# A change to a kernel

A Trainium2 kernel in Tile. Each change is traced through the code before it is run; then its result is given, and at the end why.

## The inputs

From the reference program:

~~~python
kernel_name = 'mk_adj_ffn_d4_adj_256_4dbff5'
~~~

The reference program's inputs, by name, type and shape:

~~~text
x: float32 [2708, 256]
adj: int32 [2708, 2708]
L0_gnn_Wq: float32 [128, 256]
L0_gnn_Wk: float32 [128, 256]
L0_ffn_W_fx: float32 [512, 256]
L0_ffn_b_fx: float32 [512]
L0_ffn_W_x: float32 [512, 256]
L0_ffn_b_x: float32 [512]
L0_ffn_W_slice: float32 [64, 64]
L0_ffn_b_slice: float32 [64]
L0_ffn_temperature: float32 [1, 8, 1, 1]
L0_ffn_hy_in_w: float32 [1168, 512]
L0_ffn_hy_conv_w: float32 [640, 3]
L0_ffn_hy_conv_b: float32 [640]
L0_ffn_hy_dt_bias: float32 [8]
L0_ffn_hy_A_log: float32 [8]
L0_ffn_hy_D: float32 [8]
L0_ffn_hy_fcD_w: float32 [8, 512]
L0_ffn_hy_norm_w: float32 [512]
L0_ffn_hy_out_w: float32 [512, 512]
L0_ffn_out_w: float32 [256, 512]
L0_ffn_out_b: float32 [256]
L1_gnn_W: float32 [256, 256]
L1_gnn_a1: float32 [64]
L1_gnn_a2: float32 [64]
L1_ffn_W1: float32 [256, 1024]
L1_ffn_b1: float32 [1024]
L1_ffn_Wg: float32 [1024, 8]
L1_ffn_bg: float32 [8]
L1_ffn_Wd: float32 [8, 1024, 256]
L1_ffn_bd: float32 [8, 256]
L2_gnn_W_w: float32 [256, 256]
L2_gnn_W_b: float32 [256]
L2_gnn_a: float32 [512, 1]
L2_ffn_ln1_w: float32 [256]
L2_ffn_ln2_w: float32 [256]
L2_ffn_wq: float32 [256, 256]
L2_ffn_wk: float32 [128, 256]
L2_ffn_wv: float32 [128, 256]
L2_ffn_wo: float32 [256, 256]
L2_ffn_router_w: float32 [8, 256]
L2_ffn_w1: float32 [8, 682, 256]
L2_ffn_w2: float32 [8, 256, 682]
L2_ffn_w3: float32 [8, 682, 256]
L3_gnn_W: float32 [256, 256]
L3_gnn_a: float32 [512, 1]
L3_ffn_weight: float32 [256, 256]
L3_ffn_bias: float32 [256]
~~~

## The kernel

This version passes the check below. Parts that the changes do not touch are left out, as marked.

~~~python
from contextlib import ExitStack, contextmanager, nullcontext
import concourse.bass as bass
import concourse.tile as tile
from concourse import mybir
from concourse._compat import with_exitstack
from concourse.masks import make_identity, make_lower_triangular, make_upper_triangular
F32 = mybir.dt.float32
I32 = mybir.dt.int32
U8 = mybir.dt.uint8
AF = mybir.ActivationFunctionType
ALU = mybir.AluOpType
AX = mybir.AxisListType
PSUM = bass.MemoryType.PSUM
P = 128
N = 2708
D = 256
NT = (N + P - 1) // P
LAST = NT - 1
SPARE = 32
LN_EPS = 1e-5
SLOPE = 0.2
# ... lines 22 to 24 left out
def rows(t):
    return min(P, N - t * P)
# ... lines 27 to 30 left out
def tiles_of(start, length):
    return range(start // P, (start + length + P - 1) // P)
class Net:
    def __init__(self, tc, ctx, a):
        self.tc, self.nc, self.a = tc, tc.nc, a
        nc = tc.nc
        const = ctx.enter_context(tc.tile_pool(name="const", bufs=1))
        self.const = const
        self.ident = const.tile([P, P], F32, name="ident")
        make_identity(nc, self.ident)
        self.ones = const.tile([P, P], F32, name="ones")
        nc.vector.memset(self.ones, 1.0)
        self.ln_eps = self.value(LN_EPS, "ln_eps")
        self.minus_one = self.value(-1.0, "minus_one")
        self.X = const.tile([P, NT, D], F32, name="X")
# ... lines 46 to 53 left out
        self.stats = ctx.enter_context(tc.tile_pool(name="stats", bufs=2))
    def tail_sums(self, pool, work, et, V):
        nc = self.nc
        ps = pool.tile([P, D + 1], F32, name="acc")
# ... lines 58 to 62 left out
        ps = pool.tile([P, D + 1], F32, name="acc")
# ... lines 64 to 69 left out
    def load_rows(self, pool, ap, n, name, parts=P, engine=None):
# ... lines 71 to 73 left out
    def load_weight(self, pool, ap, name, engine=None):
# ... lines 75 to 78 left out
    def ln_stats(self):
        ln = Stats(self)
        for t0 in range(0, NT, 4):
            ln.sums(t0, min(t0 + 4, NT))
            ln.roots(t0, min(t0 + 4, NT))
        self.var = ln.mv[:, :, 1]
        return ln.mean, ln.rstd
    def normed(self, out, t, ln):
        mean, rstd = ln
        r = rows(t)
        return self.nc.vector.tensor_scalar(
            out[:r], self.X[:r, t, :], mean[:r, t : t + 1], rstd[:r, t : t + 1], ALU.subtract, ALU.mult
        )
    def transposed(self, psum, src, r, tag="tp"):
        ps = psum.tile([P, 2, P], F32, name="tp", tag=tag)
        for c in range(2):
            self.nc.tensor.transpose(ps[:, c, :r], src[:r, c * P : (c + 1) * P], self.ident[:r, :r])
        return ps
    def matmul_k(self, out, lhsT, rhs, first=True, last=True):
        n = lhsT.shape[1]
        for c in range(n):
            self.nc.tensor.matmul(out, lhsT[:, c, :], rhs[:, c, :], start=first and c == 0, stop=last and c == n - 1)
class Stats:
    def __init__(self, net):
        self.net = net
        self.mv = net.stats.tile([P, NT, 2], F32, name="mv")
        self.sd = net.stats.tile([P, NT], F32, name="sd")
        self.rstd = net.stats.tile([P, NT], F32, name="rstd")
        self.mean = self.mv[:, :, 0]
    def sums(self, t0, t1, root=True):
        net, nc = self.net, self.net.nc
        g = slice(t0, t1)
        if t1 == NT:
            nc.vector.memset(self.mv[:, g, :], 1.0)
        for t in range(t0, t1):
            r = rows(t)
            st = net.stats.tile([P, 6], F32, name="bnst")
            nc.vector.bn_stats(st[:r], net.X[:r, t, :])
            last = nc.vector.bn_aggr(self.mv[:r, t, :], st[:r])
        if root:
            self.root = nc.scalar.activation(self.sd[:, g], self.mv[:, g, 1], AF.Sqrt, bias=net.ln_eps)
        return last
    def roots(self, t0, t1):
        return self.net.nc.vector.reciprocal(self.rstd[:, t0:t1], self.sd[:, t0:t1])
    def newton(self, pool, t0, t1):
        return inverse_root(self.net, pool, self.mv[:, t0:t1, 1], 1.0, LN_EPS, "nr", self.rstd[:, t0:t1])
def cosine_gnn(net, ctx, kept, x_in):
    nc, tc, a, X = net.nc, net.tc, net.a, net.X
    net.mask = ctx.enter_context(tc.tile_pool(name="mask", bufs=1)).tile([P, NT, N], U8, name="mask")
    nc.gpsimd.memset(net.mask[:, LAST, :], 0)
    with ExitStack() as ctx:
        big = ctx.enter_context(tc.tile_pool(name="g0big", bufs=1))
        rawp = ctx.enter_context(tc.tile_pool(name="g0raw", bufs=4))
        rowp = ctx.enter_context(tc.tile_pool(name="g0row", bufs=3))
# ... lines 133 to 140 left out
        for t0, t1, engine in ((0, 8, nc.sync), (8, 16, nc.scalar), (16, NT - 1, nc.sync)):
# ... lines 142 to 151 left out
        def columns(i0, iw):
            for g in groups:
                t0, n, r = g[0], len(g), rows(g[0])
# ... lines 155 to 162 left out
        def load_rows_of(i):
            row = rowp.tile([P, N], I32, name="row")
# ... lines 165 to 171 left out
        ln = net.ln_stats()
        with tc.tile_pool(name="g0p", bufs=2, space=PSUM) as psum, tc.tile_pool(name="g0w", bufs=3) as work:
            pairs = [range(t, t + 2) for t in range(0, NT - 2, 2)] + [range(NT - 2, NT - 1), range(NT - 1, NT)]
            held = {}
            def project(g):
                n, r = len(g), rows(g[0])
                ps = psum.tile([P, 2, 2, P], F32, name="tp")
                for k, t in enumerate(g):
                    net.normed(F[:, t, :D], t, ln)
                    for c in range(2):
                        nc.tensor.transpose(ps[:, k, c, :r], F[:r, t, c * P : (c + 1) * P], net.ident[:r, :r])
                ft = work.tile([P, 2, 2, P], F32, name="ft")
                nc.scalar.copy(ft[:, :n, :, :r], ps[:, :n, :, :r])
                pq = psum.tile([P, 2, 2, P], F32, name="pq")
                for k in range(n):
                    net.matmul_k(pq[:r, k].rearrange("p a b -> p (a b)"), ft[:, k, :, :r], w)
                held[g] = pq
            def normalise(g):
                n, r, t0 = len(g), rows(g[0]), g[0]
# ... lines 191 to 215 left out
        work = ctx.enter_context(tc.tile_pool(name="g0work", bufs=3))
# ... lines 217 to 265 left out
def inverse_root(net, pool, v, scale, eps, name, out=None):
# ... lines 267 to 275 left out
    for _ in range(3):
# ... lines 277 to 280 left out
def slice_logits(net, pool):
    nc, tc, a = net.nc, net.tc, net.a
    H, G, HC = 8, 64, 512
    wf = pool.tile([P, 2, HC], F32, name="wf")
    bf = pool.tile([P, HC], F32, name="bf")
    with tc.tile_pool(name="s_f", bufs=1) as fp, tc.tile_pool(name="s_fp", bufs=1, space=PSUM) as psum:
# ... lines 287 to 317 left out
def slice_ffn(net, wf, bf, early):
    nc, tc, a, X = net.nc, net.tc, net.a, net.X
    H, G, HC, L, CONV, NS = 8, 64, 512, 64, 640, 64
    with ExitStack() as ctx:
        big = ctx.enter_context(tc.tile_pool(name="s_big", bufs=1))
# ... lines 323 to 326 left out
        with ExitStack() as c2:
# ... lines 328 to 334 left out
            ln = net.ln_stats()
            with tc.tile_pool(name="s_t", bufs=3) as work, tc.tile_pool(
                name="s_tp", bufs=1, space=PSUM
            ) as psum, tc.tile_pool(name="s_z", bufs=1, space=PSUM) as pz:
                zacc = [pz.tile([P, D + 1], F32, name=f"z{m}") for m in range(4)]
                fs, pls, sws = {}, {}, {}
                def logits(t):
# ... lines 342 to 346 left out
                    ft = work.tile([P, 2, P], F32, name="ft")
                    nc.scalar.copy(ft[:, :, :r], ps[:, :, :r])
                    pl = pls[t] = psum.tile([P, HC], F32, name="pl", bufs=2)
                    net.matmul_k(pl[:r], ft[:, :, :r], wf)
                def softmax(t):
                    r = rows(t)
                    pl = pls.pop(t)
# ... lines 354 to 357 left out
                    nc.vector.tensor_reduce(m8[:r, 0, :], sw3, AX.X, ALU.max)
                    nc.vector.tensor_tensor(sw3, sw3, m8[:r, 0, :].unsqueeze(2).to_broadcast([r, H, G]), ALU.subtract)
                    nc.scalar.activation(sw[:r], sw[:r], AF.Exp)
                    nc.vector.tensor_reduce(m8[:r, 1, :], sw3, AX.X, ALU.add)
                    nc.vector.reciprocal(m8[:r, 1, :], m8[:r, 1, :])
                    nc.vector.tensor_tensor(sw3, sw3, m8[:r, 1, :].unsqueeze(2).to_broadcast([r, H, G]), ALU.mult)
                def products(t):
                    r = rows(t)
                    f, sw = fs.pop(t), sws.pop(t)
                    pt = psum.tile([P, 4, P], F32, name="pt")
                    for m in range(4):
                        nc.tensor.transpose(pt[:, m, :r], sw[:r, m * P : (m + 1) * P], net.ident[:r, :r])
                    for m in range(4):
                        nc.tensor.matmul(zacc[m], sw[:r, m * P : (m + 1) * P], f[:r], start=t == 0, stop=t == NT - 1)
                    nc.scalar.copy(swt[:, :, span(t)], pt[:, :, :r])
# ... lines 373 to 387 left out
        with tc.tile_pool(name="s_op", bufs=3, space=PSUM) as psum:
# ... lines 389 to 393 left out
def hydra(net, wp, zs, wfx, bfx, hyin, hyout, outw, mix):
    nc, tc, a = net.nc, net.tc, net.a
    H, L, HC = 8, 64, 512
    ident = net.ident
    with tc.tile_pool(name="h_w", bufs=1) as w, tc.tile_pool(name="h_p", bufs=3, space=PSUM) as psum:
        def transposes(src, n, name):
            ps = psum.tile([P, n, L], F32, name="hp", tag="hp")
            for m in range(n):
                nc.tensor.transpose(ps[:, m, :], src[:, m * P : (m + 1) * P], ident[:L, :L])
            t = w.tile([P, n, L], F32, name=name)
            nc.scalar.copy(t, ps)
# ... lines 405 to 407 left out
        for c in range(2):
            ps = psum.tile([P, HC], F32, name="hp", tag="hp")
            for m in range(4):
                nc.tensor.transpose(ps[:, m * P : (m + 1) * P], zs[:, m, c * P : (c + 1) * P], ident)
            nc.scalar.copy(zt[:, c, :], ps)
        ps = psum.tile([1, HC], F32, name="hp", tag="hp")
        for m in range(4):
            nc.tensor.transpose(ps[:, m * P : (m + 1) * P], zs[:, m, D : D + 1], ident)
        nc.scalar.copy(ztr, ps)
        ps = psum.tile([L, HC], F32, name="hp", tag="hp")
        for h in range(H):
            hs = slice(h * L, (h + 1) * L)
# ... lines 420 to 422 left out
        nc.scalar.copy(u, ps)
# ... lines 424 to 432 left out
        nc.vector.tensor_tensor(dt, pdt, dtb.unsqueeze(1).to_broadcast([L, 2, H]), ALU.add)
        def conv(n, parts, offset, name):
            cw = w.tile([parts, n, 3], F32, name=f"cw{name}")
            nc.gpsimd.dma_start(
                cw, a["conv_w"][offset : offset + n * parts].rearrange("(n p) k -> p n k", p=parts)
            )
            cb = w.tile([parts, n], F32, name=f"cb{name}")
            nc.gpsimd.dma_start(cb, a["conv_b"][offset : offset + n * parts].rearrange("(n p) -> p n", p=parts))
            ps = psum.tile([parts, n, L], F32, name="hp", tag="hp")
            for m in range(n):
                o = HC + offset + m * parts
                net.matmul_k(ps[:, m, :], hyin[:, :, o : o + parts], ut)
            pad = w.tile([parts, n, L + 2], F32, name=f"pad{name}")
            nc.vector.memset(pad, 0.0)
            nc.scalar.copy(pad[:, :, 2:], ps)
            y = w.tile([parts, n, L], F32, name=f"y{name}")
            for m in range(n):
                nc.vector.tensor_scalar(
                    y[:, m, :], pad[:, m, 0:L], cw[:, m, 0:1], cb[:, m : m + 1], ALU.mult, ALU.add
                )
                for k in (1, 2):
                    nc.vector.scalar_tensor_tensor(
                        y[:, m, :], pad[:, m, k : k + L], cw[:, m, k : k + 1], y[:, m, :], ALU.mult, ALU.add
# ... lines 456 to 460 left out
        ps = psum.tile([L, HC], F32, name="hp", tag="hp")
        for m in range(4):
            nc.tensor.transpose(ps[:, m * P : (m + 1) * P], xt[:, m, :], ident)
        xr = w.tile([L, HC], F32, name="xr")
        nc.scalar.copy(xr, ps)
        e = w.tile([L, 2, H], F32, name="e")
        nc.vector.scalar_tensor_tensor(e, dt, -1.0, dt, ALU.mult, ALU.max)
        nc.scalar.activation(e, e, AF.Exp, scale=-1.0)
# ... lines 469 to 473 left out
        same = w.tile([L, 2, H], F32, name="same")
# ... lines 475 to 482 left out
        nc.scalar.activation(alog, alog, AF.Exp)
        la = w.tile([L, 2, H], F32, name="la")
        nc.vector.scalar_tensor_tensor(
            la, dt, -1.0, alog.unsqueeze(1).to_broadcast([L, 2, H]), ALU.mult, ALU.mult
# ... lines 487 to 502 left out
        for way in range(2):
            ps = psum.tile([L, H, L], F32, name="hp", tag="hp")
            for h in range(H):
                col = la[:, way, h : h + 1].to_broadcast([L, L])
# ... lines 507 to 514 left out
            nc.scalar.activation(k, k, AF.Exp)
            gm = w.tile([L, L], F32, name=f"gm{way}")
            nc.vector.tensor_tensor(gm, g, lower if way else upper, ALU.mult)
            nc.vector.tensor_tensor(k, k, gm.unsqueeze(1).to_broadcast([L, H, L]), ALU.mult)
            nc.vector.tensor_tensor(k, k, dt[:, way, :].unsqueeze(2).to_broadcast([L, H, L]), ALU.mult)
# ... lines 520 to 531 left out
        nc.vector.tensor_tensor(
            y.rearrange("p (h c) -> p h c", c=L),
            xr.rearrange("p (h c) -> p h c", c=L),
            fc.unsqueeze(2).to_broadcast([L, H, L]),
            ALU.mult,
        )
        py = psum.tile([L, HC], F32, name="hp", tag="hp")
        for h in range(H):
            hs = slice(h * L, (h + 1) * L)
# ... lines 541 to 546 left out
        nc.vector.tensor_reduce(ss, sq, AX.X, ALU.add)
        nc.scalar.activation(ss, ss, AF.Sqrt, bias=net.ln_eps[:L], scale=1.0 / HC)
# ... lines 549 to 556 left out
        nc.scalar.copy(ot, po)
        for h in range(H):
            b = slice(h % 2 * L, h % 2 * L + L)
            pm = psum.tile([P, D], F32, name="hp", tag="hp")
            nc.tensor.matmul(pm[b], ot[b, h // 2, :], outw[b, h // 2, :], start=True, stop=True)
            nc.scalar.copy(mix[b, h // 2, :], pm[b])
def fold_scores(net, pool, w, av, heads, width, name, out=None):
    nc = net.nc
    if out is None:
        out = pool.tile([P, 2, heads], F32, name=f"{name}o")
    tmp = pool.tile([P, heads, width], F32, name=f"{name}t")
    for c in range(2):
        nc.vector.tensor_tensor(
            tmp, w[:, c, : heads * width].rearrange("p (h d) -> p h d", d=width), av, ALU.mult
        )
        nc.vector.tensor_reduce(out[:, c, :], tmp, AX.X, ALU.add)
    return out
def gat_pairs(net, e, j, i0, iw, big_p, ratio):
    nc = net.nc
    v = e[:, :iw]
    i = slice(i0, i0 + iw)
    nc.scalar.activation(v, big_p[:, i], AF.Relu, bias=net.minus_one, scale=ratio)
    return nc.vector.scalar_tensor_tensor(v, v, 1.0, net.mask[:, j, i], ALU.add, ALU.mult)
def gat_heads(net, keep):
    nc, tc, a, X = net.nc, net.tc, net.a, net.X
    H, DH = 4, 64
    cols = chunks(512)
    Q = len(cols) // 2
    parts_of = (cols[:Q], cols[Q:])
    o = keep.tile([P, len(cols), 4 * P], F32, name="o")
    rds = [keep.tile([P, 4, 4, Q], F32, name=f"rd{p}") for p in range(2)]
    def add(p, n, psum, tag):
        i0, iw = cols[n]
        its = tiles_of(i0, iw)
        pt = psum.tile([P, 4, P], F32, name="aux", tag=tag)
        for c, i in enumerate(its):
            r = rows(i)
            nc.tensor.transpose(pt[:r, c, :], o[:, n, c * P : c * P + r], net.ident)
        y = o[:, n, :].rearrange("p (c k d) -> p c k d", c=4, k=2)
        for c0, c1, r in whole_and_rest(its):
            d = rds[p].rearrange("p c (k b) q -> p c k b q", b=2)[:r, c0:c1, :, n % 2, n // 2]
            nc.vector.tensor_tensor(
                y[:r, c0:c1],
                pt[:r, c0:c1, :].rearrange("p c (k d) -> p c k d", d=DH),
                d.unsqueeze(3).to_broadcast([r, c1 - c0, 2, DH]),
                ALU.mult,
            )
            xs = X[:r, its[0] + c0 : its[0] + c1, p * 2 * DH : (p + 1) * 2 * DH]
            last = nc.vector.tensor_tensor(xs, xs, y[:r, c0:c1].rearrange("p c k d -> p c (k d)"), ALU.add)
        return last
# ... lines 607 to 613 stand in the diff
        nc.gpsimd.memset(low, 0.0)
        nc.gpsimd.memset(low[SPARE : SPARE + 1, LAST, :, Q - 1], 1.0)
        nc.vector.memset(V[:, LAST], 0.0)
        nc.vector.memset(ratio[:, LAST], 0.0)
        nc.gpsimd.memset(zero, 0.0)
        with ExitStack() as c1:
            one = c1.enter_context(tc.tile_pool(name="g1one", bufs=1))
# ... lines 621 to 671 stand in the diff
                    ps[one_row, : H * DH], fsum[:, c : c + 1], w[:, c, : H * DH], start=c == 0, stop=c == 1
                )
# ... lines 674 to 680 stand in the diff
        wide = ctx.enter_context(tc.tile_pool(name="g1wide", bufs=2))
        small = ctx.enter_context(tc.tile_pool(name="g1small", bufs=2))
        pacc = ctx.enter_context(tc.tile_pool(name="g1acc", bufs=1, space=PSUM))
        pden = ctx.enter_context(tc.tile_pool(name="g1den", bufs=1, space=PSUM))
        paux = ctx.enter_context(tc.tile_pool(name="g1aux", bufs=1, space=PSUM))
        order = ctx.enter_context(ExitStack())
        order.enter_context(tc.manual_schedule(engines={mybir.EngineType.PE}))
        for p in range(2):
            heads = (2 * p, 2 * p + 1)
            acc = [pacc.tile([P, 512], F32, name=f"acc{n}", tag=f"acc{n}") for n in range(len(cols))]
            den = pden.tile([P, 512], F32, name="den")
            def values(e, j):
                for n, (i0, iw) in enumerate(cols):
                    for k, h in enumerate(heads):
                        half = slice(k * DH, (k + 1) * DH)
                        nc.tensor.matmul(
                            acc[n][half, :iw], V[:, j, h, :], e[n][:, k, :iw], start=j == 0, stop=j == NT - 1
                        )
            def weights(e, j):
                for q in range(Q):
                    for k, h in enumerate(heads):
                        for half in range(2):
                            n = 2 * q + half
                            iw = cols[n][1]
                            g = (2 * k + half) * 32
                            nc.tensor.matmul(
                                den[g : g + Q, :iw],
                                low[:, j, h, Q - 1 - q : 2 * Q - 1 - q],
                                e[n][:, k, :iw],
                                start=False,
                                stop=j == NT - 1 and q == Q - 1,
                                skip_group_check=True,
                            )
            nc.tensor.matmul(den, zero, big_p[0:1, 0, :512], start=True, stop=False, skip_group_check=True)
            for j in range(NT):
                e = []
                for c, part in enumerate(parts_of):
                    i0, iw = part[0][0], sum(w for _, w in part)
                    both = wide.tile([P, 2, iw], F32, name=f"e{c}")
                    for k, h in enumerate(heads):
                        gat_pairs(net, both[:, k, :], j, i0, iw, big_p[:, h, :], ratio[:, j, h : h + 1])
                    e += [both[:, :, m0 - i0 : m0 - i0 + mw] for m0, mw in part]
                for step in (values, weights) if j % 2 == 0 else (weights, values):
                    step(e, j)
                if p and j < len(cols):
                    add(0, j, paux, "aux")
            ds = small.tile([P, 512], F32, name="ds", bufs=1)
            nc.vector.tensor_copy(ds, den)
            pt = paux.tile([P, 4, P], F32, name="aux")
            for c in range(4):
                nc.tensor.transpose(pt[:, c, :], ds[:, c * P : (c + 1) * P], net.ident)
# ... lines 732 to 736 left out
            for n, (i0, iw) in enumerate(cols):
                (nc.vector.tensor_copy if n % 2 else nc.scalar.copy)(o[:, n, :iw], acc[n][:, :iw])
        order.close()
    return lambda n, psum, tag: add(1, n, psum, tag)
def first_max(nc, pool, p, rev, shape, r, name):
    mx = pool.tile([P, shape[0]], F32, name=f"{name}m")
    nc.vector.tensor_reduce(mx[:r], p, AX.X, ALU.max)
    oh = pool.tile([P, *shape], F32, name=f"{name}o")
    nc.vector.tensor_tensor(oh[:r], p, mx[:r].unsqueeze(2).to_broadcast([r, *shape]), ALU.is_equal)
    nc.vector.tensor_tensor(oh[:r], oh[:r], rev[:r].unsqueeze(1).to_broadcast([r, *shape]), ALU.mult)
    kx = pool.tile([P, shape[0]], F32, name=f"{name}k")
    nc.vector.tensor_reduce(kx[:r], oh[:r], AX.X, ALU.max)
    nc.vector.tensor_tensor(oh[:r], oh[:r], kx[:r].unsqueeze(2).to_broadcast([r, *shape]), ALU.is_equal)
    return oh, mx
def softmax8(nc, pool, p, n, r, name):
    m = pool.tile([P, n], F32, name=f"{name}x")
    b = m[:r].unsqueeze(2).to_broadcast([r, n, 8])
    nc.vector.tensor_reduce(m[:r], p, AX.X, ALU.max)
    nc.vector.tensor_tensor(p, p, b, ALU.subtract)
    nc.scalar.activation(p, p, AF.Exp)
    nc.vector.tensor_reduce(m[:r], p, AX.X, ALU.add)
    nc.vector.reciprocal(m[:r], m[:r])
    nc.vector.tensor_tensor(p, p, b, ALU.mult)
def top1_ffn(net, ctx):
    nc, tc, a, X = net.nc, net.tc, net.a, net.X
    E, HID = 8, 1024
    KC = HID // P
    with ExitStack() as inner:
        held = ExitStack()
        add = gat_heads(net, held.enter_context(tc.tile_pool(name="g1keep", bufs=1, side="right")))
        big = ctx.enter_context(tc.tile_pool(name="f1big", bufs=1))
# ... lines 768 to 772 left out
        for g in range(4):
            nc.vector.tensor_copy(add4[g * 32 : (g + 1) * 32], net.ident[g * 32 : (g + 1) * 32, g * 32 : g * 32 + E])
# ... lines 775 to 778 left out
        stats = Stats(net)
        ln = stats.mean, stats.rstd
# ... lines 781 to 785 left out
        ) as rp, tc.tile_pool(name="f1work", bufs=2) as work:
            w1 = work.tile([P, 2, HID], F32, name="w1", bufs=1)
            nc.gpsimd.dma_start(w1, a["f1_w1"].rearrange("(c p) m -> p c m", p=P))
            def features(its):
                ft = work.tile([P, 2, 512], F32, name="ft")
                for k, t in enumerate(its):
                    r = rows(t)
                    f = rp.tile([P, D], F32, name="f", bufs=2)
                    if last:
                        turn(net.normed, f, t, ln)
                    else:
                        net.normed(f, t, ln)
                    ps = net.transposed(ptp, f, r)
                    nc.vector.tensor_copy(ft[:, :, k * P : k * P + r], ps[:, :, :r])
                return ft
            last = None
            def turn(step, *args, **kw):
                nonlocal last
                with tc.issue_after(last.ins) if last else nullcontext():
                    last = step(*args, **kw)
            def hidden(ft, nw):
                wide, bufs = (512, 3) if nw == 512 else (nw, 2)
                halves = [work.tile([P, KC // 2, wide], F32, name=f"ht{wide}", bufs=bufs) for _ in range(2)]
                for k in range(KC):
                    ps = ph.tile([P, 512], F32, name="h")
                    for c in range(2):
                        nc.tensor.matmul(
                            ps[:, :nw], w1[:, c, k * P : (k + 1) * P], ft[:, c, :nw], start=c == 0, stop=c == 1
                        )
                    part = halves[k // (KC // 2)][:, k % (KC // 2), :]
                    nc.scalar.activation(part[:, :nw], ps[:, :nw], AF.Gelu, bias=b1[:, k : k + 1])
                return halves
            def store(its, halves, late=False, room=()):
                for k, t in enumerate(its):
                    r = rows(t)
                    for n, half in enumerate(halves):
                        hr = room.pop(0) if late else rp.tile([P, 512], F32, name="hr", bufs=3)
                        ps = pg.tile([P, 4, P], F32, name=f"hr{n}")
                        for c in range(KC // 2):
                            nc.tensor.transpose(ps[:r, c, :], half[:, c, k * P : k * P + r], net.ident)
                        (nc.scalar.copy if n or late else nc.vector.tensor_copy)(
# ... lines 827 to 830 left out
            def gate(its, halves, nw):
                ht = [half[:, k, :] for half in halves for k in range(KC // 2)]
                pq = pg.tile([P, 512], F32, name="pq")
                for c in range(KC):
                    g = c % 4 * 32
                    nc.tensor.matmul(pq[g : g + 32, :nw], wg[:, c, :], ht[c][:, :nw], start=c < 4, stop=c >= 4)
                q4 = rp.tile([P, 512], F32, name="q4", tag="hr", bufs=3)
                nc.vector.tensor_copy(q4[:, :nw], pq[:, :nw])
# ... lines 839 to 843 left out
                for _ in route.chunk(rp, pg, its[0], len(its), None):
                    pass
            blocks, kept = chunks(512), []
            tiles = [(tiles_of(*b)[0], tiles_of(*b)[-1] + 1) for b in blocks]
            turn(add, 0, ptp, "tp")
            turn(stats.sums, *tiles[0])
            turn(add, 1, ptp, "tp")
            turn(stats.roots, *tiles[0])
            ft = features(tiles_of(*blocks[0]))
            turn(stats.sums, *tiles[1], root=False)
            turn(add, 2, ptp, "tp")
            turn(stats.sums, *tiles[2], root=False)
            turn(stats.newton, rp, tiles[1][0], tiles[2][1])
            for n, (n0, nw) in enumerate(blocks):
                its = tiles_of(n0, nw)
                halves = hidden(ft, nw)
                if n + 1 < len(blocks):
                    ft = features(tiles_of(*blocks[n + 1]))
                if n == 0:
                    for m in range(3, len(blocks)):
                        turn(add, m, ptp, "tp")
                        turn(stats.sums, *tiles[m], root=False)
                    turn(stats.newton, rp, tiles[3][0], NT)
# ... lines 867 to 870 left out
                gate(its, halves, nw)
                kept.append((its, halves))
                if n + 2 < len(blocks):
                    stored = store(*kept.pop())
                    with tc.issue_after(stored.ins):
                        for e in range(2 * n, 2 * n + 2):
                            nc.sync.dma_start(wd[:, e], a["f1_wd"][e].rearrange("(c p) m -> p c m", p=P))
            spare = [work.tile([P, 2, 512], F32, name="spare", tag="ft") for _ in range(2)]
# ... lines 879 to 887 left out
        ) as py, tc.tile_pool(name="f1s", bufs=3) as sp, tc.tile_pool(name="f1wt", bufs=1) as one:
# ... lines 889 to 901 left out
            def numbers(group, at):
                g = slice(group[0], group[-1] + 1)
                here = slice(at, at + len(group))
                ps = pt.tile([P, len(group)], F32, name="node", bufs=1)
                nc.tensor.transpose(ps, rowed[here, :], net.ident[here, here])
                nc.vector.tensor_copy(number[:, g], ps)
                return ps
            def places(group, ps):
                g = slice(group[0], group[-1] + 1)
                at = sp.tile([P, E + 1], F32, name="at", bufs=1)[:, : len(group)]
# ... lines 912 to 921 left out
            def transposes(s):
                hr = held.pop(s)
                ht = sp.tile([P, 2, 4, P], F32, name="ht")
                for n in range(2):
                    ps = pt.tile([P, 4, P], F32, name=f"ht{n}", bufs=2)
                    for c in range(KC // 2):
                        nc.tensor.transpose(ps[:, c, :], hr[:, n, c, :], net.ident)
                    (nc.scalar.copy if n else nc.vector.tensor_copy)(ht[:, n], ps)
                return ht
            def expert(engine, s):
                if s < E:
                    return slice(s, s + 1)
# ... lines 934 to 986 left out
class Head:
    def __init__(self, net, pool, work, key, bias, engine=None):
        nc, a = net.nc, net.a
        self.net, self.work = net, work
        engine = engine or nc.gpsimd
        self.w = w = pool.tile([P, 2, D + 1], F32, name=f"{key}w")
        engine.dma_start(w[:, :, :D], a[f"{key}_w"].rearrange("(c p) m -> p c m", p=P))
        self.av = net.load_rows(work, a[f"{key}_a"], 2 * D, "av", engine=engine)
        self.a1 = pool.tile([P, 2, 1], F32, name=f"{key}a1")
# ... lines 996 to 1000 left out
    def fold(self):
        net, nc, work, av, bv = self.net, self.net.nc, self.work, self.av, self.bias
# ... lines 1003 to 1013 left out
def gat_single(net, key, head, feed, elu):
    nc, tc, a, X = net.nc, net.tc, net.a, net.X
    W = 6 * P
    w, a1, bias = head.w, head.a1, head.bias
    with ExitStack() as ctx:
        big = ctx.enter_context(tc.tile_pool(name=f"{key}big", bufs=1))
        small = ctx.enter_context(tc.tile_pool(name=f"{key}small", bufs=2))
        V = big.tile([P, NT, D + 1], F32, name="V")
        ratio = big.tile([P, NT], F32, name="ratio")
        big_p = big.tile([P, N], F32, name="big_p")
# ... lines 1024 to 1027 left out
        nc.scalar.activation(small.tile([P, 1], F32, name="warm", bufs=1), net.ln_eps, AF.Sqrt)
        blocks = chunks(512)
        parts = big.tile([P, NT // 2, 2], F32, name="parts")
        ln = Stats(net)
        with ExitStack() as c1:
            work = c1.enter_context(tc.tile_pool(name=f"{key}pre", bufs=2))
            psum = c1.enter_context(tc.tile_pool(name=f"{key}p", bufs=2, space=PSUM))
# ... lines 1035 to 1041 left out
            def project(n):
                n0, nw = blocks[n]
                its = tiles_of(n0, nw)
                ft = work.tile([P, 2, 512], F32, name="ft")
                for k in range(0, len(its), 2):
                    pair = its[k : k + 2]
                    ps = psum.tile([P, 2, 2 * P], F32, name="tp")
                    for m, t in enumerate(pair):
                        r, f = rows(t), fs.pop(t)
                        for c in range(2):
                            nc.tensor.transpose(
                                ps[:, c, m * P : m * P + r], f[:r, c * P : (c + 1) * P], net.ident[:r, :r]
                            )
                    pw = (len(pair) - 1) * P + rows(pair[-1])
                    for c in range(2):
                        nc.scalar.activation(
                            ft[:, c, k * P : k * P + pw],
                            ps[:, c, :pw],
                            AF.Copy,
                            accum_out=parts[:, 2 * n + k // 2, c : c + 1],
                        )
                    for m, t in enumerate(pair):
                        r = rows(t)
                        pv = psum.tile([P, D + 1], F32, name="pv", bufs=3)
                        net.matmul_k(pv[:r], ft[:, :, (k + m) * P : (k + m) * P + r], w)
                        low = V[:r, t, D : D + 1]
                        with tc.issue_after(ln.root.ins) if t == 0 else nullcontext():
                            nc.scalar.activation(low, pv[:r, D:], AF.Exp, scale=SLOPE)
                        nc.scalar.activation(ratio[:r, t : t + 1], pv[:r, D:], AF.Exp, scale=1.0 - SLOPE)
                        if n < 4:
                            nc.scalar.activation(V[:r, t, :D], pv[:r, :D], AF.Copy, scale=low)
                        else:
                            with tc.issue_after(last.ins):
                                nc.vector.tensor_scalar(V[:r, t, :D], pv[:r, :D], low, None, ALU.mult)
                ps = psum.tile([P, 512], F32, name="s1p")
                for c in range(2):
                    nc.tensor.matmul(
                        ps[:, :nw], a1[:, c, :].to_broadcast([P, P]), ft[:, c, :nw], start=c == 0, stop=c == 1
                    )
                nc.scalar.activation(
                    big_p[:, n0 : n0 + nw], ps[:, :nw], AF.Exp, scale=1.0 - SLOPE, bias=0.0 if bias is None else head.grow
                )
# ... lines 1084 to 1086 left out
            def turn(step, *args, **kw):
                nonlocal last
                with tc.issue_after(last.ins) if last else nullcontext():
                    new = step(*args, **kw)
                last = new or last
# ... lines 1092 to 1121 left out
            ps = psum.tile([P, D], F32, name="pv", bufs=3)
# ... lines 1123 to 1126 left out
        work = ctx.enter_context(tc.tile_pool(name=f"{key}work", bufs=3))
# ... lines 1128 to 1178 left out
def decoder_ffn(net, ctx):
    nc, tc, a = net.nc, net.tc, net.a
    big = ctx.enter_context(tc.tile_pool(name="d_big", bufs=1))
# ... lines 1182 to 1197 left out
        def head(work=None):
# ... lines 1199 to 1210 left out
        self.net, self.ctx = net, ctx
# ... lines 1212 to 1228 left out
class Routing:
    E = 8
    def __init__(self, net, pool, dram, choices, key):
        nc, tc, E = net.nc, net.tc, self.E
        self.net, self.pool, self.key, self.choices = net, pool, key, choices
        self.tiles = slot_tiles(choices)
# ... lines 1235 to 1240 left out
        self.one = pool.tile([P, choices, NT, E], F32, name=f"{key}one")
# ... lines 1242 to 1248 left out
        self.before = pool.tile([P, P], F32, name=f"{key}before")
        make_upper_triangular(nc, self.before, diag=False)
# ... lines 1251 to 1258 left out
        S = self.tiles
        self.s = pool.tile([P, S], F32, name=f"{key}s")
        self.at = pool.tile([P, 1], F32, name=f"{key}at")
# ... lines 1262 to 1268 left out
        self.sums = pool.tile([P, 4, 4 + E], F32, name=f"{key}sums")
# ... lines 1270 to 1278 left out
        self.row = pool.tile([1, S], I32, name=f"{key}row")
# ... lines 1280 to 1288 left out
    def chunk(self, work, psum, t0, n, source, tag="pr"):
        net, nc, tc, E = self.net, self.net.nc, self.net.tc, self.E
        key = self.key
        rest = self.logits[:, t0 : t0 + n, :]
        for c in range(self.choices):
            one, _ = first_max(nc, work, rest, net.rev, (n, E), P, f"{key}f{c}")
# ... lines 1295 to 1312 left out
        ps = psum.tile([P, n, E], F32, name="rank", tag=tag)
# ... lines 1314 to 1327 left out
        for k in range(n):
            r = rows(t0 + k)
            if self.choices == 1:
                row = self.tag[:, t0 + k, 0:1]
            else:
                row = source(t0 + k)
# ... lines 1334 to 1345 left out
        ps = psum.tile([P, E], F32, name="so_many", tag=tag)
        nc.tensor.matmul(ps, self.net.ones, self.count, start=True, stop=True)
# ... lines 1348 to 1354 left out
    def finish(self, psum=None, tag="total"):
        net, nc, tc, E, S = self.net, self.net.nc, self.net.tc, self.E, self.tiles
        past, total, whole, sums = self.past, self.total, self.whole, self.sums
        n = sums[:, 0, 4:]
        with nullcontext(psum) if psum else tc.tile_pool(name=f"{self.key}finp", bufs=1, space=PSUM) as psum:
# ... lines 1360 to 1376 left out
        row = self.own = self.pool.tile([P, S], F32, name=f"{self.key}own")
# ... lines 1378 to 1389 left out
    def passed(self):
        E, S = self.E, self.tiles
# ... lines 1392 to 1398 left out
        nc, E, S = self.net.nc, self.E, self.tiles
# ... lines 1400 to 1419 left out
        more = self.net.nc.values_load(self.further, min_val=0, max_val=self.tiles * (1 + self.E * P))
# ... lines 1421 to 1431 left out
    def load(self, s, f, engine=None):
# ... lines 1433 to 1436 left out
        with nullcontext() if s in (self.E, self.usual) else self.net.tc.issue_after(self.loaded.ins):
            row = sync.value_load(
# ... lines 1439 to 1444 left out
    def where(self, work, s, f, cut=False):
# ... lines 1446 to 1448 left out
        at = work.tile([P, 1], F32, name="second", bufs=3)
# ... lines 1450 to 1463 left out
        tc.declare_no_dep(i.ins, group=f"{self.key}results", reason="rows are distinct")
# ... lines 1465 to 1468 left out
        net, nc, X = self.net, self.net.nc, self.net.X
        loaded = []
        queues = nc.sync, nc.gpsimd
        for n, (n0, nw) in enumerate(chunks(512)):
# ... lines 1473 to 1495 left out
def attention(net, route, ln2, router, weights, mixture):
    nc, tc, a, X = net.nc, net.tc, net.a, net.X
    G, DH = 2, 64
    cols = chunks(512)
    halves = (slice(0, DH), slice(DH, P))
    with ExitStack() as ctx:
        one = ctx.enter_context(tc.tile_pool(name="a_one", bufs=1))
        core = ctx.enter_context(ExitStack())
        rp = core.enter_context(tc.tile_pool(name="a_r", bufs=2))
# ... lines 1505 to 1508 left out
        ln = net.ln_stats()
        both = one.tile([P, NT], F32, name="both")
        square = one.tile([P, NT], F32, name="square")
        for t0, t1 in ((0, 4), (4, 12), (12, NT)):
# ... lines 1513 to 1517 left out
        big = core.enter_context(tc.tile_pool(name="a_big", bufs=1))
        qp = core.enter_context(tc.tile_pool(name="a_q", bufs=2))
        sp = core.enter_context(tc.tile_pool(name="a_s", bufs=4))
        s1 = core.enter_context(tc.tile_pool(name="a_s1", bufs=2))
# ... lines 1522 to 1527 left out
        pp = proj.enter_context(tc.tile_pool(name="a_p", bufs=2))
# ... lines 1529 to 1536 left out
        def project(n):
# ... lines 1538 to 1541 left out
            ft = pp.tile([P, 2, 512], F32, name="ft")
# ... lines 1543 to 1547 left out
            for k in range(0, len(its), 2):
                pair = its[k : k + 2]
                ps = aux.tile([P, 2, 2 * P], F32, name="tp", tag="aux")
# ... lines 1551 to 1556 left out
                nw = (len(pair) - 1) * P + rows(pair[-1])
                nc.scalar.copy(ft[:, :, k * P : k * P + nw], ps[:, :, :nw])
                yield
            ps = aux.tile([P, 4, G, DH], F32, name="pv", tag="aux")
# ... lines 1561 to 1588 left out
        outs, sums, es = {}, {}, {}
# ... lines 1590 to 1643 left out
        def send(n, rp, aux, tag="aux"):
# ... lines 1645 to 1667 left out
            root = inverse_root(net, rp, ss, 1.0 / D, 1e-6, "rr")
            yield
            for k in range(0, len(its), 2):
                pair = its[k : k + 2]
                ps = aux.tile([P, 2, 2 * P], F32, name="tp", tag=tag)
# ... lines 1673 to 1678 left out
                nw = (len(pair) - 1) * P + rows(pair[-1])
# ... lines 1680 to 1712 left out
        ready, closed, ending, at = [0], [], [], [0, 0, 0]
        with tc.manual_schedule(engines={mybir.EngineType.PE}):
            for _ in project(0):
                pass
            steps = [
# ... lines 1718 to 1757 left out
def experts(net, route, weights, after, rest, head, shares):
# ... lines 1759 to 1761 left out
    with ExitStack() as ctx:
        work = ctx.enter_context(tc.tile_pool(name="e_work", bufs=2))
        pf = ctx.enter_context(tc.tile_pool(name="e_f", bufs=1, space=PSUM))
        ph = ctx.enter_context(tc.tile_pool(name="e_h", bufs=1, space=PSUM))
        py = ctx.enter_context(tc.tile_pool(name="e_y", bufs=1, space=PSUM))
        w2 = weights.w2
        fs, fts, tos, es, halves, hhs = {}, {}, {}, {}, {}, {}
        def fetch(s, engine=None):
            fs[s] = work.tile([P, D + 2], F32, name="f", bufs=E)
            route.load(s, fs[s], engine)
        def front(s):
            f = fs[s]
            ps = net.transposed(pf, f, P)
            ft = fts[s] = work.tile([P, 2, P], F32, name="ft", bufs=3)
# ... lines 1776 to 1824 left out
        def through(s0, s1, beside=iter(()), cut=False):
# ... lines 1826 to 1881 left out
        def routing():
            pool = ctx.enter_context(ExitStack())
            yield from rest(pool.enter_context(tc.tile_pool(name="e_r", bufs=1)), pf, "tp")
# ... lines 1885 to 1898 left out
            nc.scalar.activation(work.tile([P, 1], F32, name="warm", bufs=1), net.ln_eps, AF.Silu)
# ... lines 1900 to 1907 left out
        return route.combine(ctx.enter_context(net.tc.tile_pool(name="g2y", bufs=1)))
    gat_single(net, "g2", head, results, False)
def elu_gnn(net, kept, head, route):
    def results(ctx):
        rest = route.combine(ctx.enter_context(net.tc.tile_pool(name="g3y", bufs=1)))
# ... lines 1913 to 1918 left out
def linear_ffn(net, out):
    nc, tc, a, X = net.nc, net.tc, net.a, net.X
    with ExitStack() as ctx:
        big = ctx.enter_context(tc.tile_pool(name="f3big", bufs=1))
        work = ctx.enter_context(tc.tile_pool(name="f3work", bufs=3))
        psum = ctx.enter_context(tc.tile_pool(name="f3p", bufs=3, space=PSUM))
        w = net.load_weight(big, a["f3_wT"], "w")
        b = net.load_rows(big, a["f3_b"], D, "b")
        ln = net.ln_stats()
        for t in range(NT):
# ... lines 1929 to 1932 left out
            ft = work.tile([P, 2, P], F32, name="ft")
# ... lines 1934 to 1941 left out
def net_kernel(ctx, tc, a, out):
    nc = tc.nc
    net = Net(tc, ctx, a)
    dram = ctx.enter_context(tc.tile_pool(name="dram", bufs=1, space=bass.MemoryType.DRAM))
    kept = dram.tile([N, N], U8, name="kept")
    net.hs = dram.tile([Routing.E * CAP, D + 2], F32, name="hs")
# ... lines 1948 to 1956 left out
    with ExitStack() as mixture:
        head, route = decoder_ffn(net, mixture)
        with ExitStack() as graph:
            net.mask = graph.enter_context(tc.tile_pool(name="mask2", bufs=1)).tile([P, NT, N], U8, name="mask2")
# ... lines 1961 to 1971 left out
def mark_empty(net):
    row = net.mask[SPARE : SPARE + 1, LAST, :]
# ... lines 1974 to 1981 left out
def layout(inp):
# ... lines 1983 to 1989 left out
    pair = [0, 2, 1, 3]
# ... lines 1991 to 2062 left out
~~~

## The check

Each version is built for the chip and then run in the instruction-level simulator with its race detector on. The run must end, and the outputs must be finite and agree with the reference within bounds. A version can fail by a data race, a semaphore race, a deadlock, NaN or inf, wrong values, a read of memory that it has not written, or a refusal by the build. The simulator fills memory that was never written with NaN and refuses most reads of bytes that still belong to an earlier tile. Tile gives a tile its slot at its first write; tiles of one tag take their slots in the order in which the code first writes them, while other ready work may be reordered; a deadlock over slots is found when the kernel is built. The race detector takes semaphore waits and drains, with what follows from them, as order. Queue order serves between TensorE's matmuls and transposes, except in the row-tile case below; on another engine it does not order a compute instruction's write after an earlier compute instruction's read, whatever the distance. It also counts as data races, when nothing orders them, two engines on one PSUM bank and 32-partition quadrant, reads included; two matmuls from different row tiles of one tiling mode into one bank and quadrant; and two Pool instructions in which different Q7 cores both read or both write the same 16 partitions, the cores being counted from each operand's start partition. A wait on an engine's compute instruction covers its earlier compute instructions. Most reads of SBUF or PSUM bytes last written under another tensor's name are refused, padding included.

## Change 1, to the kernel above

~~~diff
--- before.py
+++ after.py
@@ -607,7 +607,7 @@
     with ExitStack() as ctx:
         big = ctx.enter_context(tc.tile_pool(name="g1big", bufs=1))
         big_p = big.tile([P, H, N], F32, name="big_p")
-        ratio = big.tile([P, NT, H], F32, name="ratio")
+        ratio = big.tile([P, NT, 2 * H], F32, name="ratio")
         V = big.tile([P, NT, H, DH], F32, name="V")
         low = big.tile([P, NT, H, 2 * Q - 1], F32, name="low")
         zero = big.tile([1, P], F32, name="zero1")
@@ -621,51 +621,106 @@
             work = c1.enter_context(tc.tile_pool(name="g1work", bufs=3))
             psum = c1.enter_context(tc.tile_pool(name="g1p", bufs=1, space=PSUM))
             fsum = one.tile([P, 2], F32, name="fsum")
-            spread = one.tile([P, 2, P], F32, name="spread")
-            w = one.tile([P, 2, H * DH + H], F32, name="w")
-            nc.gpsimd.dma_start(w[:, :, : H * DH], a["g1_w"].rearrange("(c p) m -> p c m", p=P))
+            HD = H * DH
+            w = one.tile([P, 2, HD + 2 * H], F32, name="w")
+            nc.gpsimd.dma_start(w[:, :, :HD], a["g1_w"].rearrange("(c p) m -> p c m", p=P))
             av = one.tile([P, 2, DH], F32, name="av")
             for n in range(2):
                 nc.gpsimd.dma_start(av[:, n, :], a[f"g1_a{n + 1}"].partition_broadcast(P))
-            a1 = fold_scores(net, one, w, av[:, 0, :].unsqueeze(1).to_broadcast([P, H, DH]), H, DH, "a1")
-            a2 = fold_scores(net, one, w, av[:, 1, :].unsqueeze(1).to_broadcast([P, H, DH]), H, DH, "a2")
-            nc.vector.tensor_copy(w[:, :, H * DH :], a2)
-            nc.vector.memset(spread, 0.0)
-            nc.vector.tensor_copy(spread.rearrange("p c (h k) -> p c h k", h=H)[:, :, :, 0], a1)
-            ln = net.ln_stats()
+            for n in range(2):
+                fold_scores(
+                    net, one, w, av[:, n, :].unsqueeze(1).to_broadcast([P, H, DH]), H, DH, f"a{n + 1}",
+                    w[:, :, HD + (1 - n) * H : HD + (2 - n) * H],
+                )
+            spread = [one.tile([P, H, 32], F32, name=f"spread{k}") for k in range(4)]
+            for t in spread:
+                nc.gpsimd.memset(t, 0.0)
+            ln = Stats(net)
+            for t0 in range(0, NT - 2, 4):
+                ln.sums(t0, t0 + 4)
+                ln.roots(t0, t0 + 4)
+            with tc.issue_after(ln.root.ins):
+                nc.scalar.activation(one.tile([P, 1], F32, name="warm"), net.ln_eps, AF.Exp)
+            ln.sums(NT - 2, NT, root=False)
+            ln.newton(one, NT - 2, NT)
             parts = one.tile([P, len(cols), 2], F32, name="parts")
-            for n, (n0, nw) in enumerate(cols):
-                ft = work.tile([P, 2, 512], F32, name="ft")
-                for k, t in enumerate(tiles_of(n0, nw)):
+            steps = [(n, k) for n, (n0, nw) in enumerate(cols) for k in range(0, len(tiles_of(n0, nw)), 2)]
+            fts, lines = {}, {}
+            def pair_of(n, k):
+                return list(enumerate(tiles_of(*cols[n])))[k : k + 2]
+            def turn(n, k):
+                if k == 0:
+                    fts[n] = work.tile([P, 2, 512], F32, name="ft", bufs=2)
+                pair = pair_of(n, k)
+                ps = psum.tile([P, 2, 2 * P], F32, name="tp", bufs=2)
+                for m, t in pair:
+                    r, o = rows(t), (m - k) * P
+                    f = work.tile([P, D], F32, name="f", bufs=4)
+                    net.normed(f, t, (ln.mean, ln.rstd))
+                    for c in range(2):
+                        nc.tensor.transpose(ps[:, c, o : o + r], f[:r, c * P : (c + 1) * P], net.ident[:r, :r])
+                pw = (len(pair) - 1) * P + rows(pair[-1][1])
+                nc.scalar.copy(fts[n][:, :, k * P : k * P + pw], ps[:, :, :pw])
+            def project(n, k):
+                n0, nw = cols[n]
+                for m, t in pair_of(n, k):
                     r = rows(t)
-                    f = work.tile([P, D], F32, name="f")
-                    net.normed(f, t, ln)
-                    ps = net.transposed(psum, f, r)
-                    nc.scalar.copy(ft[:, :, k * P : k * P + r], ps[:, :, :r])
-                    pv = psum.tile([P, H * DH + H], F32, name="pv", bufs=2)
-                    net.matmul_k(pv[:r], ft[:, :, k * P : k * P + r], w)
-                    s2 = pv[:r, H * DH :]
+                    pv = psum.tile([P, HD + 2 * H], F32, name="pv", bufs=3)
+                    net.matmul_k(pv[:r], fts[n][:, :, m * P : m * P + r], w)
                     lt = low[:r, t, :, Q - 1]
-                    nc.scalar.activation(lt, s2, AF.Exp, scale=SLOPE)
-                    nc.scalar.activation(ratio[:r, t, :], s2, AF.Exp, scale=1.0 - SLOPE)
+                    nc.scalar.activation(ratio[:r, t, :], pv[:r, HD:], AF.Exp, scale=1.0 - SLOPE)
+                    nc.scalar.activation(lt, pv[:r, HD : HD + H], AF.Exp, scale=SLOPE)
+                    nc.gpsimd.tensor_copy(spread[t % 4][:r, :, 0], ratio[:r, t, H:])
                     nc.vector.tensor_tensor(
                         V[:r, t],
-                        pv[:r, : H * DH].rearrange("p (h d) -> p h d", d=DH),
+                        pv[:r, :HD].rearrange("p (h d) -> p h d", d=DH),
                         lt.unsqueeze(2).to_broadcast([r, H, DH]),
                         ALU.mult,
                     )
-                nc.vector.tensor_reduce(parts[:, n, :], ft[:, :, :nw], AX.X, ALU.add)
-                ps = psum.tile([P, 512], F32, name="s1p")
-                net.matmul_k(ps[:, :nw], spread, ft[:, :, :nw])
-                s1 = work.tile([P, 512], F32, name="s1")
-                nc.scalar.copy(s1[:, :nw], ps[:, :nw])
-                ps = psum.tile([P, H, 512], F32, name="pp")
-                for h in range(H):
-                    row = slice(32 * h, 32 * h + 1)
-                    nc.tensor.matmul(ps[:, h, :nw], net.ones[row, :], s1[row, :nw], start=True, stop=True)
-                nc.scalar.activation(big_p[:, :, n0 : n0 + nw], ps[:, :, :nw], AF.Exp, scale=1.0 - SLOPE)
+                if m * P + P >= nw:
+                    nc.vector.tensor_reduce(parts[:, n, :], fts[n][:, :, :nw], AX.X, ALU.add)
+            def line(n, k):
+                if k == 0:
+                    lines[n] = psum.tile([P, 512], F32, name="line")
+                for m, t in pair_of(n, k):
+                    r = rows(t)
+                    nc.tensor.transpose(
+                        lines[n][:, m * P : m * P + r],
+                        spread[t % 4][:r].rearrange("p h k -> p (h k)"),
+                        net.ident[:r, :r],
+                    )
+            def broadcast(n):
+                n0, nw = cols[n]
+                s1 = work.tile([P, 512], F32, name="s1", bufs=2)
+                nc.vector.tensor_copy(s1[:, :nw], lines.pop(n)[:, :nw])
+                for h0 in range(0, H, 2):
+                    yield
+                    ps = psum.tile([P, 2, 512], F32, name="pp")
+                    for m in range(2):
+                        row = slice(32 * (h0 + m), 32 * (h0 + m) + 1)
+                        nc.tensor.matmul(ps[:, m, :nw], net.ones[row, :], s1[row, :nw], start=True, stop=True)
+                    nc.scalar.copy(big_p[:, h0 : h0 + 2, n0 : n0 + nw], ps[:, :, :nw])
+            with tc.manual_schedule(engines={mybir.EngineType.PE}):
+                turn(*steps[0])
+                later = iter(())
+                for s in range(len(steps) + 1):
+                    if s < len(steps):
+                        project(*steps[s])
+                    if s + 1 < len(steps):
+                        turn(*steps[s + 1])
+                    next(later, None)
+                    if s:
+                        line(*steps[s - 1])
+                        n, k = steps[s - 1]
+                        if s == len(steps) or steps[s][0] > n:
+                            for _ in later:
+                                pass
+                            later = broadcast(n)
+                            next(later)
+                for _ in later:
+                    pass
             nc.vector.tensor_reduce(fsum, parts.rearrange("p n c -> p c n"), AX.X, ALU.add)
-            ps = psum.tile([P, H * DH + H], F32, name="pv", bufs=2)
+            ps = psum.tile([P, HD + 2 * H], F32, name="pv", bufs=3)
             one_row = slice(SPARE, SPARE + 1)
             for c in range(2):
                 nc.tensor.matmul(
@@ -674,7 +729,7 @@
             nc.vector.tensor_scalar(
                 V[one_row, LAST].rearrange("p h d -> p (h d)"), ps[one_row, : H * DH], 1.0 / N, None, ALU.mult
             )
-            ps = psum.tile([NT, P], F32, name="s1p")
+            ps = psum.tile([P, 512], F32, name="line")[:NT, :P]
             nc.tensor.transpose(ps, net.empty, net.ident)
             nc.vector.tensor_copy(net.flags, ps)
             mark_empty(net)
~~~

### Trace

1. The hunks, in order.
- Hunk 1: `ratio` grows from [P,22,4] to [P,22,8].
- Hunk 2a: `w` grows to [P,2,264]; `fold_scores` writes a1 into columns 260:264 (n=0) and a2 into 256:260 (n=1). Four `spread{k}` tiles [P,4,32] are zeroed by GpSimd.
- Hunk 2b: the statistics are split; tiles 20 and 21 use `newton`; a `warm` Exp is added.
- Hunk 2c: `turn`, `project`, `line` and `broadcast` run under a manual PE schedule, with PSUM tags `tp`×2, `pv`×3, `line`, `pp`.
- Hunk 2d and 3: the last `pv` takes the new shape; the flags transpose moves to tag `line`.

2. Constants. NT = (2708+127)//128 = 22 and rows(21) = 2708−2688 = 20. `chunks` is left out. Blocks of 512 give five whole blocks and one of 148, so Q = 3. Blocks 0 to 4 hold 4 tiles and block 5 holds tiles 20 and 21. `steps` has 11 entries, (0,0),(0,2),…,(4,2),(5,0).

3. Does PSUM fit? Per partition: `tp` is 2·256·4 = 2048 B, 1 bank ×2 = 2. `pv` is 264·4 = 1056 B, 1 bank ×3 = 3. `line` is 2048 B, 1 bank. `pp` is 4096 B, 2 banks. The sum is 8. The Trainium skill, "PSUM — Partial Sum Buffer", gives 8 banks of 2 KiB. The old version used 1+2+1+4 = 8 in the same scope, so no other pool held a bank there. The fit is exact.

4. Do values survive the column move? `pv[:, 256:260]` is s2 and `pv[:, 260:264]` is s1. `ratio[:r,t,:]` = exp(0.8·[s2,s1]), so the later `ratio[:, j, h : h + 1]` with h<4 still reads exp(0.8·s2). `lt` reads `pv[:r, HD : HD + H]`, which is s2. `big_p` was exp of the broadcast s1 and is now the broadcast of exp(0.8·s1), placed by `nc.scalar.copy`. `fold_scores` reads `w[:, c, :256]` and writes the disjoint columns `out[:, c, :]`. All 264 columns are written before the matmul reads them.

5. Are the statistics complete? `range(0, 20, 4)` covers tiles 0 to 19. `ln.sums(20, 22, root=False)` has t1 == NT, so `mv[:, 20:22]` is set to 1.0 first and partitions 20 to 127 of tile 21 are defined. `newton` writes `rstd[:, 20:22]`; the body of `inverse_root` is left out, and its arguments have the form that `top1_ffn` passes. The old `ln_stats` also set `self.var`; its reader is left out, and `attention` calls `ln_stats` itself. The `ln.root` that `issue_after` takes is from the call with t0 = 16.

6. Name shadowing. `r, o = rows(t), (m - k) * P` binds `o` inside `turn` only, so the outer `o` tile that `add` uses is intact. `for t in spread` leaves a `t` that the inner functions rebind locally. In `project`, `m` after the loop is the last pair index: for (0,0) 256 ≥ 512 is false, for (0,2) 512 ≥ 512 is true, and for (5,0) 256 ≥ 148 is true. Each `parts[:, n]` is written once.

7. Coverage of `ft`. turn(0,0) writes columns 0:256 and turn(0,2) writes 256:512. turn(5,0) has pw = 128+20 = 148, matching nw. In `ps` the four transposes fill [c, 0:128] and [c, 128:148], which is what the copy reads. No unwritten column is read.

8. The loop by hand, with slots.
- s=0: project(0,0), turn(0,2).
- s=1: project(0,2), turn(1,0), line(0,0), which takes the one `line` slot.
- s=2: project(1,0), turn(1,2), line(0,2); steps[2][0] = 1 > 0, so broadcast(0) copies `line` to `s1` and yields.
- s=3: project(1,2), turn(2,0), heads 0 and 1 of block 0, line(1,0). The new `line` tile needs only the copy issued at s=2.
- s=4: heads 2 and 3 of block 0, line(1,2), drain, broadcast(1).
- s=10: project(5,0), line(4,2), broadcast(4) starts.
- s=11: heads 0 and 1 of block 4, line(5,0), the drain does heads 2 and 3, broadcast(5) starts, and the last loop completes it.

turn(2,0) reuses the slot of `fts[0]`, whose last readers were issued at s=1. The second `pp` waits for the ScalarE copy of the first, which depends only on earlier PE work. Every slot wait points backwards in PE order, so no cycle forms.

9. Does `spread[t % 4]` get overwritten early? project at s writes tiles 2s and 2s+1. line at s reads tiles 2s−2 and 2s−1. At s=2 the writes go to spread0 and spread1 (tiles 4, 5), which line(0,0) read at s=1, and the reads are of spread2 and spread3. At s=11 tiles 20 and 21 are read from spread0 and spread1, with `[:r]` = 20 rows for tile 21. The distance of four is enough, and Tile tracks the write after read across GpSimd and PE.

10. The GpSimd copy. `nc.gpsimd.tensor_copy(spread[t % 4][:r, :, 0], ratio[:r, t, H:])` has both operands in SBUF, so it is legal. Both start at partition 0, as do the memsets beside it. The Trainium skill, "GPSIMD Engine Reference", has core k serve partitions 16k to 16k+15 and warns that consecutive Pool instructions do not order different cores. Here the same core touches the same partitions each time, so that warning does not bite. The one memset starting at partition `SPARE` = 32 writes `low`, and the new copies write `spread` from partition 0: they share no bytes, but different Q7 cores write partitions 32 to 47, so the pair still needs an order.

11. The `line` transposes. The input is [r,128] and the output [128,r], so partition 32h holds head h and the other rows are the memset zeros. `s1[:, :nw]` reads the columns that were written: 512, or 148 for block 5. For tile 21 the contraction is 20 rows starting at partition 0, beside tile 20's 128 rows, in one bank. Both start at row 0, so they are not different row tiles, and queue order serves.

12. Row tiles in `pp`. Heads h0 and h0+1 read rows 32·h0 and 32·(h0+1) and write `ps[:, 0]` and `ps[:, 1]`. Each is 2048 B, a bank of its own. The same PSUM page forbids different row tiles in one bank at once. Bank 0 sees row 0 and later row 64, but the second tile receives the slot only after the ScalarE copy, which waited on the first matmuls. That semaphore chain orders them.

13. Two engines on `pv`. ScalarE reads it twice and VectorE once. The VectorE multiply reads `lt`, written by the second activation, now the last ScalarE reader, and a wait on it covers the first. `tp` and `pp` are read by ScalarE only, and `line` by VectorE only. The final `line` tile is written and read as [:22,:128].

14. SBUF. The main growth per partition is 352 B for `ratio`, 2048 B for `spread` against 1024 B before, and 1 KiB more for `f`. `ft` drops from 3 to 2 slots (−4 KiB) and `s1` from 3 to 2 (−2 KiB). While `g1one` and `g1work` are open the net change is a decrease; beside `g1wide`, opened after them, the 352 B of `ratio` remain as growth.

15. Weighing. No step reached a failure. The riskiest new accesses are the row-tile matmuls into the reused `pp` slot, closed by `nc.scalar.copy(big_p[...], ps[:, :, :nw])` standing between the two tiles, and the GpSimd copy. The exact 8-bank fit and the unseen `inverse_root` leave some risk. The forecast is a pass.

Verdict before the run: it passes the check (chance of passing: 80 in 100).

### Result

The version passed the check.

## Why change 1 passed

A near version failed with a data race:

~~~text
PsumBankConflict: PSUM bank conflict (core 0): PE WRITE(pp_3859) and the earlier PE WRITE(pp_3859) both use PSUM bank 6, partitions 0-31, and nothing orders them: the earlier instruction is PE instruction #1316 and engine PE is only synchronized with PE instructions through #1307. PSUM collision: two Tensor Engine matmuls from different row tiles (stationary operands at SBUF partitions 0 and 32, tiling mode 32x128) write the same PSUM bank quadrant (partitions 0-127 and 0-127) without ordering. The PE array runs different row tiles of one tiling mode concurrently; on trn2 this is NRT error 1004 (PSUM_COLLISION) at 4 or more fp32 columns per matmul and silently wrong sums at 1-2 columns.
[cut]
~~~

From that version to this one:

~~~diff
--- before.py
+++ after.py
@@ -694,14 +694,11 @@
                 s1 = work.tile([P, 512], F32, name="s1", bufs=2)
                 nc.vector.tensor_copy(s1[:, :nw], lines.pop(n)[:, :nw])
-                for c0 in range(0, nw, 2 * P):
-                    cw = min(2 * P, nw - c0)
+                for h0 in range(0, H, 2):
                     yield
-                    ps = psum.tile([P, H, 2 * P], F32, name="pp")
-                    for h in range(H):
-                        row = slice(32 * h, 32 * h + 1)
-                        nc.tensor.matmul(
-                            ps[:, h, :cw], net.ones[row, :], s1[row, c0 : c0 + cw], start=True, stop=True
-                        )
-                    nc.scalar.copy(big_p[:, :, n0 + c0 : n0 + c0 + cw], ps[:, :, :cw])
+                    ps = psum.tile([P, 2, 512], F32, name="pp")
+                    for m in range(2):
+                        row = slice(32 * (h0 + m), 32 * (h0 + m) + 1)
+                        nc.tensor.matmul(ps[:, m, :nw], net.ones[row, :], s1[row, :nw], start=True, stop=True)
+                    nc.scalar.copy(big_p[:, h0 : h0 + 2, n0 : n0 + nw], ps[:, :, :nw])
             with tc.manual_schedule(engines={mybir.EngineType.PE}):
                 turn(*steps[0])
~~~

The weak place is `broadcast`, where the stationary operand `net.ones[row, :]` starts at partitions 0, 32, 64 and 96: four row tiles. The Trainium skill, "PSUM — Partial Sum Buffer", states that different row tiles may not write one bank at once; the message gives the same rule.

The near version had `psum.tile([P, H, 2 * P], F32, name="pp")`. A head took 256·4 = 1024 B, so heads 0 and 1 shared one 2048 B bank, and heads 2 and 3 the other. `for h in range(H)` issued them back to back with queue order only. The message names stationary operands at partitions 0 and 32 in bank 6 of `pp_3859`: heads 0 and 1.

This version has `psum.tile([P, 2, 512], F32, name="pp")`. The tile is still 4096 B, but `ps[:, m, :nw]` starts at m·2048 B, one bank a matmul. The first bank sees rows 0 then 64, the second rows 32 then 96, in successive tiles of one slot. The next tile waits for `nc.scalar.copy(big_p[:, h0 : h0 + 2, n0 : n0 + nw], ps[:, :, :nw])`, which waited on both matmuls. The old `[P, H, 512]` tile was protected by the same 2048 B stride. On the chip: not run.

The trace in hindsight. Step 12 decided it: "Each is 2048 B, a bank of its own", with the ScalarE copy ordering the reused slot. Step 2 assumed the left-out `chunks`; `tiles_of` is printed. Step 5 rested on the left-out `inverse_root` and on the unseen reader of `self.var`. Step 11 argued the 20-row transpose from the common start partition alone. The run settles, for the simulator, the 8-bank fit, `newton` on tiles 20 and 21, the dropped `self.var`, the GpSimd copies and the 20-row transpose in `line`.

To carry over. When a PSUM tile is reshaped for matmuls whose stationary operands start at different partitions (0, 32, 64, 96), compute each output's byte offset and confirm that each row tile has its own 2 KiB bank. Where a slot is reused by another row tile, find the wait or drain that stands between the two writes, such as a wait on the reader's semaphore.
